# A change to a kernel

A Trainium2 kernel in raw Bass for eight cores. Each change is traced through the code before it is run; then its result is given, and at the end why.

## The inputs

From the reference program:

~~~python
kernel_name = 'mk_vit_tower_d4_tok_img256_r4_0267ca'
~~~

The reference program's inputs, by name, type and shape, before any split over the cores:

~~~text
x: float32 [2, 64, 128, 64]
L0_tok_W: float32 [64, 1152]
L0_attn_W: float32 [64, 64]
L0_ffn_gate_w: float32 [64, 16]
L0_ffn_gate_b: float32 [16]
L0_ffn_w1: float32 [16, 64, 128]
L0_ffn_w2: float32 [16, 64, 128]
L0_ffn_w3: float32 [16, 128, 64]
L1_attn_ln1_g: float32 [64]
L1_attn_ln1_b: float32 [64]
L1_attn_qkv_w: float32 [64, 192]
L1_attn_qkv_b: float32 [192]
L1_attn_bias_table: float32 [1023]
L1_attn_scale: float32 []
L1_attn_proj_w: float32 [64, 64]
L1_attn_proj_b: float32 [64]
L1_attn_ln2_g: float32 [64]
L1_attn_ln2_b: float32 [64]
L1_ffn_router_w: float32 [8, 64]
L1_ffn_w1: float32 [8, 64, 64]
L1_ffn_b1: float32 [8, 64]
L1_ffn_w2: float32 [8, 64, 64]
L1_ffn_b2: float32 [8, 64]
L2_attn_Wq: float32 [4, 64, 64]
L2_attn_Wk: float32 [4, 64, 64]
L2_attn_Wv: float32 [4, 64, 64]
L2_attn_Wo: float32 [4, 64, 64]
L2_attn_bo: float32 [4, 64]
L2_attn_ln1_g: float32 [4, 64]
L2_attn_ln1_b: float32 [4, 64]
L2_attn_W1: float32 [4, 64, 256]
L2_attn_b1: float32 [4, 256]
L2_attn_W2: float32 [4, 256, 64]
L2_attn_b2: float32 [4, 64]
L2_attn_ln2_g: float32 [4, 64]
L2_attn_ln2_b: float32 [4, 64]
L2_ffn_router_w1: float32 [64, 32]
L2_ffn_router_b1: float32 [32]
L2_ffn_router_w2: float32 [32, 6]
L2_ffn_router_b2: float32 [6]
L2_ffn_expert_w1: float32 [6, 64, 64]
L2_ffn_expert_b1: float32 [6, 64]
L2_ffn_expert_w2: float32 [6, 64, 64]
L2_ffn_expert_b2: float32 [6, 64]
L2_ffn_expert_w3: float32 [6, 64, 64]
L2_ffn_expert_b3: float32 [6, 64]
L3_attn_WQ: float32 [64, 512]
L3_attn_WK: float32 [64, 512]
L3_attn_WV: float32 [64, 512]
L3_attn_Wout: float32 [512, 64]
L3_attn_bout: float32 [64]
L3_ffn_sW1: float32 [64, 64]
L3_ffn_sb1: float32 [64]
L3_ffn_sW2: float32 [64, 128]
L3_ffn_sb2: float32 [128]
L3_ffn_sW3: float32 [128, 64]
L3_ffn_sb3: float32 [64]
L3_ffn_eW1: float32 [4, 64, 128]
L3_ffn_eb1: float32 [4, 128]
L3_ffn_eW2: float32 [4, 128, 64]
L3_ffn_eb2: float32 [4, 64]
L3_ffn_eW3: float32 [4, 64, 64]
L3_ffn_eb3: float32 [4, 64]
L3_ffn_gW: float32 [64, 4]
L3_ffn_gb: float32 [4]
~~~

## The kernel

This version passes the check below. Parts that the changes do not touch are left out, as marked.

~~~python
from contextlib import ExitStack
import numpy as np
import concourse.bass as bass
from concourse import mybir
F32 = mybir.dt.float32
F32R = mybir.dt.float32r
U32 = mybir.dt.uint32
ACT = mybir.ActivationFunctionType
ALU = mybir.AluOpType
AX = mybir.AxisListType
P = 128
CORES, BATCHES = 8, 2
SHARES = CORES // BATCHES
C, TIME, V = 64, 128, 64
D = 64
# ... lines 16 to 18 left out
NT = N // P
BANK = 512
G = N // BANK
TPG = BANK // P
OWN = N // SHARES
NTO = OWN // P
# ... lines 25 to 31 left out
LAYERS, FF, HEADS2 = 4, 256, 8
# ... lines 33 to 36 left out
HALF = TPG // 2 * P
# ... lines 38 to 128 left out
        self.sem, self.base = nc.alloc_semaphore(name), 0
# ... lines 130 to 133 left out
def wide(ap, n):
    return ap.unsqueeze(2).to_broadcast([ap.shape[0], ap.shape[1], n])
def rows_over(ap, n):
    return ap.unsqueeze(1).to_broadcast([ap.shape[0], n, ap.shape[1]])
class Tower:
# ... lines 139 to 142 left out
    def sb(self, name, shape, dt=F32, ctx=None):
        self.named[name] = self.named.get(name, 0) + 1
        if self.named[name] > 1:
            name = f"{name}_{self.named[name]}"
        return (ctx or self.ctx).enter_context(self.nc.sbuf_tensor(name, shape, dt))
    def counter(self, name):
        if name not in self.counters:
            self.counters[name] = Signal(self.nc, name)
        return self.counters[name]
    def w(self, name):
        return self.w_full[:, self.full[name]]
    def r(self, name):
        return self.w_row[:, self.row[name]]
    def keep_warm(self, bank, products):
        for _ in range(products):
            self.nc.tensor.matmul(self.ps[:, bank, :], self.idle[:, 0:P], self.idle[:, :], start=True, stop=True)
def embed_stage(tw, x, wk, early, full, row):
    nc, h, ps = tw.nc, tw.h, tw.ps
    NB = NPATCH + 1
    PARTS = 2
    NI = NPATCH // 2 // PARTS
    wk_landed, ident_landed, attn_landed = (nc.alloc_semaphore(n) for n in ("wk_landed", "ident_landed", "attn_landed"))
    x_landed = [nc.alloc_semaphore(f"x_landed{b}") for b in range(PARTS)]
    taps_ready, taps_copied, conv_ready, conv_copied, turned = (
        nc.alloc_semaphore("embed_" + n) for n in ("taps_ready", "taps_copied", "conv_ready", "conv_copied", "turned"))
    idle_made = nc.alloc_semaphore("idle_made")
    TAPS, TURN, IDLE = 4, 2, 6
    with ExitStack() as ctx:
# ... lines 171 to 176 left out
        ident = tw.full["ident"]
        block = ctx.enter_context(nc.Block())
        @block.sync
        def _(sp):
            sp.dma_start(wks[:, :], wk).then_inc(wk_landed, 16)
            blocks = x[0].rearrange("c (m u s) v -> u c m (s v)", u=2, s=4)
            first = 2 * NI + 1
            for part, m in enumerate((slice(0, first), slice(first, NPATCH))):
                for u in range(2):
                    rows = xs[64 * u:64 * u + 64]
# ... lines 187 to 191 left out
            sp.dma_start(tw.w_full[:, ident], full[:, ident]).then_inc(ident_landed, 16)
# ... lines 193 to 196 left out
            sp.dma_start(tw.w_full[:, ident.stop:], full[:, ident.stop:]).then_inc(tw.full_landed, 16)
            sp.dma_start(tw.w_row[:, :], row.partition_broadcast(P)).then_inc(tw.row_landed, 16)
        @block.scalar
        def _(act):
# ... lines 201 to 204 left out
            act.wait_ge(turned, 2)
            nc.scalar.copy(h[:, TPG:NT, :].rearrange("p t j -> p (t j)"), ps[:, TURN + 1, 0:TPG * D])
        @block.tensor
        def _(pe):
            pe.wait_ge(wk_landed, 16)
            width = TAP_FEATURES * PATCH // 2
            for n in range(TAP_SETS):
                for u in range(2):
                    dft = wks[:, TAP_SETS * C + u * width:TAP_SETS * C + (u + 1) * width]
                    bank, c = TAPS + n // 5, n % 5 * width
# ... lines 215 to 221 left out
            for b in range(PARTS):
                pe.wait_ge(x_landed[b], 16 * 2 * (b + 1))
                for k in range(8):
                    hh, s = k // 4, k % 4
                    for par in range(2):
                        first = 2 * NI * b + hh + par
# ... lines 228 to 232 left out
            for vhi in range(4):
                mm = nc.tensor.transpose(ps[:, TURN + vhi // 2, vhi % 2 * P:(vhi % 2 + 1) * P],
                                         ht[:, 16 * vhi:16 * vhi + 16, :].rearrange("p v n -> p (v n)"), tw.w("ident"))
                if vhi % 2:
                    mm.then_inc(turned, 1)
        @block.vector
        def _(dve):
# ... lines 240 to 249 left out
            dve.wait_ge(turned, 1)
# ... lines 251 to 258 left out
class Norm:
    def __init__(self, tw, ctx, tpg=TPG, halves=G, twice=False, kind="ln_"):
        self.tw, self.tpg, self.halves, self.twice, self.begun = tw, tpg, halves, twice, 0
        nt = halves * tpg
        self.moments, self.xc = tw.sb("ln_moments", [P, nt, 3], ctx=ctx), tw.sb("ln_xc", [P, nt, D], ctx=ctx)
        self.rstd = tw.sb("ln_rstd", [P, nt], ctx=ctx)
        self.widened = tw.sb("ln_widened", [P, nt], ctx=ctx)
        self.taken, self.eps_added, self.rooted, self.centred, self.gained, self.normed = (
            tw.counter(kind + n) for n in ("taken", "eps_added", "rooted", "centred", "gained", "normed"))
    def half(self, b):
        return slice(self.tpg * b, self.tpg * (b + 1))
    def begin(self, dve, x):
        self.tile_moments(dve, x, 0, 0)
        self.centre(dve, x, 0, 0)
    def begin_root(self, pool):
        self.root(pool, 0, 0)
        self.begun = 1
    def roots(self, pool):
        for b in range(self.begun, self.halves):
            self.root(pool, b, b)
    def tile_moments(self, dve, x, b, n):
# ... lines 280 to 289 stand in the diff
        t = self.half(b)
        dve.wait_ge(self.taken.sem, self.taken(n + 1))
        self.tw.nc.vector.tensor_scalar(self.widened[:, t], self.moments[:, t, 2], by / D, more, ALU.mult, ALU.add)\
            .then_inc(self.eps_added.sem, 1)
    def root(self, pool, b, n):
        t = self.half(b)
        pool.wait_ge(self.eps_added.sem, self.eps_added(n + 1))
# ... lines 297 to 305 stand in the diff
        dve.wait_ge(self.centred.sem, self.centred(n + 1))
        nc.vector.tensor_tensor(self.xc[:, t, :], self.xc[:, t, :], rows_over(gamma, self.tpg), ALU.mult)\
            .then_inc(self.gained.sem, 1)
    def scale(self, dve, y, b, n, gained=False, copies=None):
        nc, t = self.tw.nc, self.half(b)
        ready = self.gained if gained else self.centred
        dve.wait_ge(ready.sem, ready(n + 1))
        dve.wait_ge(self.rooted.sem, self.rooted(n + 1))
        if copies:
            shape = [P, self.tpg, copies, D]
            ins = nc.vector.tensor_tensor(y[:, t], self.xc[:, t, :].unsqueeze(2).to_broadcast(shape),
                                          self.rstd[:, t].unsqueeze(2).unsqueeze(3).to_broadcast(shape), ALU.mult)
        else:
            ins = nc.vector.tensor_tensor(y[:, t, :], self.xc[:, t, :], wide(self.rstd[:, t], D), ALU.mult)
        ins.then_inc(self.normed.sem, 1)
    def keep_warm(self, pe, bank, first, products, early=False):
        self.tw.keep_warm(bank, products)
        for s, n in ((self.taken, 1), (self.taken, self.halves), (self.normed, 1))[:2 if early else 3]:
            pe.wait_ge(s.sem, s(first + n))
            self.tw.keep_warm(bank, products)
    def rows(self, dve, x, b_first):
# ... lines 327 to 333 left out
def norm_stage(tw, src, affine=None, keep=None, router=None, load=None, norm=None, warm=3, own=False):
    nc = tw.nc
    turned, xt_copied, xt_last = tw.counter("ln_turned"), tw.counter("ln_xt_copied"), tw.counter("ln_xt_last")
    IDLE = 1
    with ExitStack() as ctx:
        norm = norm or (Norm(tw, ctx, NTO, 1) if own else Norm(tw, ctx))
        H = norm.halves
        COLS = NTO * P if own else TPG // 2 * P
# ... lines 342 to 355 left out
        def _(dve):
# ... lines 357 to 359 left out
            dve.wait_ge(turned.sem, turned(H))
            last, source = tw.xt[:, COLS * (H - 1):COLS * H], tw.ps[:, H - 1, 0:COLS]
            if affine:
                ins = nc.vector.tensor_scalar(last, source, affine[0], affine[1], ALU.mult, ALU.add)
            else:
                ins = nc.vector.tensor_copy(last, source)
            ins.then_inc(xt_last.sem, 1)
# ... lines 367 to 369 left out
        def _(act):
            for g in range(H - 1):
                act.wait_ge(turned.sem, turned(g + 1))
                dst, source = tw.xt[:, COLS * g:COLS * (g + 1)], tw.ps[:, g, 0:COLS]
                if affine:
                    ins = nc.scalar.activation(dst, source, ACT.Identity, bias=affine[1], scale=affine[0])
                else:
                    ins = nc.scalar.copy(dst, source)
                ins.then_inc(xt_copied.sem, 1)
# ... lines 379 to 386 left out
        def _(pe):
            norm.keep_warm(pe, IDLE, 0, warm, True)
            for i in range(H):
                pe.wait_ge(norm.normed.sem, norm.normed(i + 1))
                for k in range(COLS // P):
                    mm = nc.tensor.transpose(tw.ps[:, i, k * P:(k + 1) * P], pair_of(COLS // P * i + k), tw.w("ident"))
                mm.then_inc(turned.sem, 1)
            if router:
                for g in range(H):
                    if g < H - 1:
                        pe.wait_ge(xt_copied.sem, xt_copied(g + 1))
# ... lines 398 to 410 left out
def attention_stage(tw, name, groups, QT, scale, query, keys, value, post, bias_strips, finish, out, beside=None,
                    behind=None, following=None, warm=0):
    nc, ps = tw.nc, tw.ps
    UG = 2 * QT
    NG = len(groups)
    U = UG * NG
    KPU = NT // UG
    Q = QT * P
# ... lines 419 to 421 left out
        tw.counter(x) for x in ("o_ready", "o_copied", "y_ready", "y_scaled", "inv_ready", "y_added"))
    unscaled = tw.counter("s_unscaled")
    S_BANK, T_BANK, O_BANK = 0, 4, 6
    n_add = 2 if finish != "store" else 0
    with ExitStack() as ctx:
# ... lines 427 to 489 left out
        def _(act):
            for i in range(U + 2 * UG + 5):
# ... lines 492 to 513 left out
                if s == 0 and 0 <= g < NG:
# ... lines 515 to 517 left out
                    nc.scalar.copy(o_sb[:, g % 2, :], ps[:, O_BANK + g % 2, 0:Q]).then_inc(o_copied.sem, 1)
        @block.vector
        def _(dve):
            for i in range(U + 2 * UG + 5):
# ... lines 522 to 565 left out
                if s == 0 and 0 <= g < NG:
# ... lines 567 to 570 left out
                    rows = ps[:, O_BANK + g % 2, 0:Q].rearrange("p (n e) -> p n e", n=UG)
                    if finish == "store":
                        for j in range(2):
                            ins = nc.vector.tensor_tensor(
                                out(g, j), ps[:, O_BANK + g % 2, 0:Q].rearrange("p (n j e) -> p n j e", n=QT, j=2)[:, :, j],
                                wide(inv[:, g, :, j], D), ALU.mult)
                        ins.then_inc(y_scaled.sem, 1)
# ... lines 578 to 607 left out
def project_stage(tw, queries, keys=None, values=None):
    nc, ps, xt = tw.nc, tw.ps, tw.xt
    q_made, q_even, q_odd, k_made, k_even, k_odd, v_made, v_copied = (
        tw.counter("pj_" + x) for x in ("q_made", "q_even", "q_odd", "k_made", "k_even", "k_odd", "v_made", "v_copied"))
    HALF = TPG // 2 * P
    wq, qb, qt = queries
    with ExitStack() as ctx:
        block = ctx.enter_context(nc.Block())
        @block.tensor
        def _(pe):
            for b in range(G):
                cols = slice(HALF * b, HALF * (b + 1))
# ... lines 620 to 641 left out
        def _(act):
            for b in range(G):
                cols = slice(HALF * b, HALF * (b + 1))
# ... lines 645 to 647 left out
                if keys:
                    act.wait_ge(k_made.sem, k_made(b + 1))
                    nc.scalar.activation(keys[2][0:D, cols], ps[0:D, 4 + 2 * b, 0:HALF], ACT.Identity,
                                         bias=keys[1][0:D]).then_inc(k_even.sem, 1)
        @block.vector
        def _(dve):
            for b in range(G):
                cols = slice(HALF * b, HALF * (b + 1))
                dve.wait_ge(q_made.sem, q_made(b + 1))
                if not keys:
                    nc.vector.tensor_copy(qt[:, 1, cols], ps[:, 2 * b + 1, 0:HALF]).then_inc(q_odd.sem, 1)
                    continue
                nc.vector.tensor_scalar(qt[:, 1, cols], ps[:, 2 * b + 1, 0:HALF], qb, None, ALU.add).then_inc(q_odd.sem, 1)
# ... lines 661 to 663 left out
            if values:
                dve.wait_ge(v_made.sem, v_made(1))
                for r in range(2):
                    ins = nc.vector.tensor_tensor(values[2][:, r:NT:2, :],
                                                  ps[:, r, 0:NT // 2 * D].rearrange("p (k d) -> p k d", d=D),
                                                  rows_over(values[1], NT // 2), ALU.add)
                ins.then_inc(v_copied.sem, 1)
# ... lines 671 to 678 left out
def own_project_stage(tw, a, qt, value_weights, vt):
    nc, ps, xt = tw.nc, tw.ps, tw.xt
# ... lines 681 to 684 left out
    with ExitStack() as ctx:
# ... lines 686 to 704 left out
        def _(act):
# ... lines 706 to 709 left out
            for t in range(0, NT, 2):
                act.wait_ge(v_made.sem, v_made(t + 1))
                nc.scalar.copy(vt[:, t, :], ps[:, (4 + t) % 8, :]).then_inc(v_even.sem, 1)
# ... lines 713 to 726 left out
class Router:
    def __init__(self, tw, experts, gate, bias, second_softmax, selectors, ups, next_func=None, hidden=None, own=False):
        self.tw, self.E, self.gate, self.bias, self.second = tw, experts, gate, bias, second_softmax
        self.selectors, self.ups, self.next_func, self.hidden = selectors, ups, next_func, hidden
        self.own, self.halves, self.tpg = own, 1 if own else G, NTO if own else TPG
        self.nt, self.w = self.halves * self.tpg, self.tpg * P
        self.made, self.step, self.ex, self.turned, self.cleared = (
            tw.counter(x) for x in ("rt_made", "rt_step", "rt_exp", "rt_turned", "rt_cleared"))
        self.hidden_made, self.hidden_kept = tw.counter("rt_hidden_made"), tw.counter("rt_hidden_kept")
        self.GAP = 3
        self.TURN = 5
# ... lines 738 to 742 left out
        tw, E, nt = self.tw, self.E, self.nt
# ... lines 744 to 757 left out
        self.both = tw.sb("rt_both", [P, nt, E], ctx=ctx)
# ... lines 759 to 764 left out
        tw, E = self.tw, self.E
# ... lines 766 to 770 left out
    def score(self, pe, g):
        nc, tw, E = self.tw.nc, self.tw, self.E
        if self.hidden:
            cols = slice(g * HALF, (g + 1) * HALF)
# ... lines 775 to 793 left out
    def keep_warm(self, pe, products):
        for step in range(1, self.LAST - 1, 2):
            pe.wait_ge(self.step.sem, self.after(step, self.halves - 1))
            self.tw.keep_warm(4, products)
    def turn(self, pe):
        nc, tw = self.tw.nc, self.tw
        for g in range(self.halves):
# ... lines 801 to 804 left out
            mm.then_inc(self.turned.sem, 1)
    def exponentials(self, act):
        nc, tw = self.tw.nc, self.tw
        def half(b):
            return slice(self.tpg * b, self.tpg * (b + 1))
# ... lines 810 to 827 left out
        for g in range(1, self.halves, 2):
            act.wait_ge(self.turned.sem, self.turned(g + 1))
# ... lines 830 to 835 left out
    def choose(self, dve):
        nc, tw, E = self.tw.nc, self.tw, self.E
        def half(b):
            return slice(self.tpg * b, self.tpg * (b + 1))
        def tiles(b):
            return range(self.tpg * b, self.tpg * (b + 1))
        lg, top, idx, idf, wt, hit, c2, both, cp = (self.lg, self.top, self.idx, self.idf, self.wt, self.hit, self.c2,
                                                    self.both, self.cp)
# ... lines 844 to 846 left out
        def done(b, ins):
            taken[b] += 1
            ins.then_inc(self.step.sem, 1)
            return taken[b]
        dve.wait_ge(self.cleared.sem, self.cleared(2))
        for b in range(self.halves):
# ... lines 853 to 855 left out
            else:
                bias = self.bias.unsqueeze(1).unsqueeze(1).to_broadcast([P, self.tpg // 2, 2, E])
                done(b, nc.vector.tensor_tensor(self.by_pair(lg[:, half(b), 0:E]), self.logits(b), bias, ALU.add))
        for b in range(self.halves):
            wait_step(b, 1)
            for t in tiles(b):
                ins = nc.vector.max(top[:, t, :], lg[:, t, :])
# ... lines 863 to 873 left out
        for b in range(self.halves):
            for t in tiles(b):
                ins = nc.vector.max_index(idx[:, t, :], top[:, t, :], lg[:, t, :])
# ... lines 877 to 907 left out
        for b in range(self.halves):
            wait_step(b, hits + 3)
            for k in range(2):
                ins = nc.vector.tensor_tensor(c2[:, half(b), k], hit[:, half(b), k], wide(wt[:, half(b), k], E), ALU.mult)
# ... lines 912 to 922 left out
        for g in range(0, self.halves, 2):
            dve.wait_ge(self.turned.sem, self.turned(g + 1))
# ... lines 925 to 934 left out
class SwigluUps:
    def __init__(self, tw, ctx):
        self.tw, self.ahead = tw, 1
# ... lines 938 to 940 left out
    def products(self, pe, e):
        nc, tw = self.tw.nc, self.tw
        for bank, name, taken, made in ((0, "l0_w1", self.silu, self.up), (2, "l0_w2", self.gated, self.up2)):
            first = tw.early_lay[name].start + e * H0
# ... lines 945 to 958 left out
def spread_weights(tw, selector, done):
    for r in range(2):
        mm = tw.nc.tensor.matmul(tw.ps[:, 4 + r, :], selector, tw.ct.rearrange("p (k r c) -> p r k c", r=2, c=P)[:, r],
                                 start=True, stop=True)
    mm.then_inc(done.sem, 1)
class PairUps:
    def __init__(self, tw, ctx, pairs, w1, b1, func, two_layers):
        self.tw, self.pairs, self.w1, self.b1, self.func, self.two_layers = tw, pairs, w1, b1, func, two_layers
# ... lines 967 to 971 left out
    def bank(self, u):
        return 2 * (u % self.ahead)
    def products(self, pe, u):
        nc, tw = self.tw.nc, self.tw
# ... lines 976 to 981 left out
    def activate(self, act, u):
# ... lines 983 to 985 left out
        self.tw.nc.scalar.activation(self.hidden[:, u % 2, :], tw_banks(self.tw, self.bank(u)), self.func,
                                     bias=self.b1(u)).then_inc(self.act1.sem, 1)
class OwnUps:
    def __init__(self, tw, ctx, pairs, w1, b1, func, shared):
        self.tw, self.pairs, self.w1, self.b1, self.func, self.shared = tw, pairs, w1, b1, func, shared
# ... lines 991 to 998 left out
        nc, tw = self.tw.nc, self.tw
# ... lines 1000 to 1007 left out
    def activate(self, act, u):
# ... lines 1009 to 1011 left out
        for k, b in enumerate([self.shared["b1"]] if self.is_shared(u) else self.b1(u)):
            ins = self.tw.nc.scalar.activation(self.hidden[:, u % 2, k, :], self.tw.ps[:, 2 * (u % 2) + k, 0:self.width],
                                               self.func, bias=b)
        ins.then_inc(self.act1.sem, 1)
def sums_out(tw, act, yt, down, downs, y_copied):
    act.wait_ge(down.sem, down(downs))
    for b in range(G):
        cols = slice(TPG // 2 * P * b, TPG // 2 * P * (b + 1))
        tw.nc.scalar.copy(yt[:, cols], tw.ps[:, 6, cols]).then_inc(y_copied.sem, 1)
def swiglu_experts_stage(tw, h, ups, later, following):
    nc, ps = tw.nc, tw.ps
# ... lines 1023 to 1025 left out
    Y = 6
    FINAL = (7, 0)
    with ExitStack() as ctx:
# ... lines 1029 to 1058 left out
                    mm = nc.tensor.transpose(ps[:, FINAL[b], k * P:(k + 1) * P], yt[:, c:c + P], tw.w("ident"))
# ... lines 1060 to 1066 left out
        def _(dve):
# ... lines 1068 to 1078 left out
            for b in range(G):
# ... lines 1080 to 1083 left out
                rows = h[:, TPG * b:TPG * b + TPG, :]
# ... lines 1085 to 1090 left out
def pair_experts_stage(tw, h, ups, mid, w3, b3, extra, following):
    nc, ps = tw.nc, tw.ps
    U = ups.pairs
# ... lines 1094 to 1096 left out
    MID, Y = 2, 6
    FINAL = (7, 0)
    with ExitStack() as ctx:
# ... lines 1100 to 1126 left out
                    nc.tensor.matmul(ps[:, FINAL[b], 0:TPG * D], tw.w("ident"),
                                     rows[:, TPG * b:TPG * b + TPG, :].rearrange("p t d -> p (t d)"),
                                     start=(n == 0), stop=False)
# ... lines 1130 to 1160 left out
                    mm = nc.tensor.matmul(ps[:, FINAL[b], k * P:(k + 1) * P], yt[:, c:c + P], tw.w("ident"),
                                          start=False, stop=(k == TPG // 2 - 1))
                mm.then_inc(y_ready.sem, 1)
        @block.scalar
        def _(act):
            for u in range(U):
                if u >= ups.ahead:
                    ups.activate(act, u)
                if mid is not None:
# ... lines 1170 to 1172 left out
                    nc.scalar.activation(a2[:, u % 2, :], tw_banks(tw, MID), ACT.Relu, bias=mid[1](u)).then_inc(act2.sem, 1)
            sums_out(tw, act, yt, down, U, y_copied)
        @block.vector
        def _(dve):
# ... lines 1177 to 1186 left out
            for b in range(G):
# ... lines 1188 to 1191 left out
                nc.vector.tensor_copy(h[:, TPG * b:TPG * b + TPG, :],
                                      ps[:, FINAL[b], 0:TPG * D].rearrange("p (k d) -> p k d", d=D)).then_inc(y_added.sem, 1)
# ... lines 1194 to 1204 left out
def own_experts_stage(tw, h, ups, mid, w3, b3, extra):
    nc, ps = tw.nc, tw.ps
    pairs, shared, is_shared, NS, W = ups.pairs, ups.shared, ups.is_shared, ups.units, ups.width
    U, groups, tpg = NS, 1, NTO
# ... lines 1209 to 1211 left out
    Y, HIDS = 6, 4
    with ExitStack() as ctx:
# ... lines 1214 to 1220 left out
        def _(pe):
            for i in range(U + 4):
# ... lines 1223 to 1233 left out
                        mm = nc.tensor.matmul(ps[:, MID, 0:W], shared["w2"], a1[:, u % 2, 0, :], start=True, stop=True)
# ... lines 1235 to 1249 left out
                if 0 <= u < U and not is_shared(u):
                    t, q = u // NS, u % NS
                    cols = slice(t * W, (t + 1) * W)
                    if u >= 1:
                        pe.wait_ge(hid_ready.sem, hid_ready(u))
                    nc.tensor.matmul(ps[:, SPREAD, 0:W],
                                     tw.sel64[:, 2 * q:2 * q + 2, :].rearrange("p a b -> p (a b)"),
                                     tw.ct[:, cols], start=True, stop=True).then_inc(tw.spread_ready.sem, 1)
                t = (i - 3) // NS - 1
                if (i - 3) % NS == 0 and 0 <= t < groups:
                    pe.wait_ge(y_copied.sem, y_copied(t + 1))
                    for k in range(tpg):
                        dst = ps[:, Y + t % 2, k * D:(k + 1) * D]
# ... lines 1263 to 1267 left out
        def _(act):
            for i in range(U + 4):
# ... lines 1270 to 1279 left out
                if (i - 2) % NS == 0 and 0 <= t < groups:
                    act.wait_ge(down.sem, down(NS * (t + 1)))
                    nc.scalar.copy(yt[:, t % 2, :], ps[:, Y + t % 2, 0:W]).then_inc(y_copied.sem, 1)
        @block.vector
        def _(dve):
            for i in range(U + 5):
# ... lines 1286 to 1299 left out
                if (i - 4) % NS == 0 and 0 <= t < groups:
                    rows = h[:, tpg * t:tpg * t + tpg, :]
                    nc.vector.tensor_tensor(rows, rows, extra, ALU.add).then_inc(y_kept.sem, 1)
                    dve.wait_ge(y_kept.sem, y_kept(t + 1))
                    dve.wait_ge(y_ready.sem, y_ready(t + 1))
                    nc.vector.tensor_tensor(rows, rows, ps[:, Y + t % 2, 0:tpg * D].rearrange("p (k d) -> p k d", d=D),
# ... lines 1306 to 1311 left out
    for s in (y_copied, y_ready, y_added):
        s.passed(groups)
    y_kept.passed(groups)
def encoder_layers_stage(tw, x, h, matrices, norm, following):
    nc, ps = tw.nc, tw.ps
    DH = D // HEADS2
# ... lines 1318 to 1325 stand in the diff
        tw.counter("en_" + s) for s in ("qv_made", "values_copied", "q_max", "q_less", "q_exp", "q_sum", "q_inv",
                                        "q_normed", "q_turned", "q_copied"))
    ctx_made, ctx_masked, k_inv, cw_made, cw_first, cw_second, y_made, cleared, k_sum = (
        tw.counter("en_" + s) for s in ("ctx_made", "ctx_masked", "k_inv", "cw_made", "cw_first", "cw_second", "y_made",
                                        "cleared", "k_sum"))
    h_added = tw.counter("en_h_added")
    once_widened, once_rooted, x_made = (tw.counter("en_" + s) for s in ("once_widened", "once_rooted", "x_made"))
# ... lines 1333 to 1338 stand in the diff
        return slice(HALF * b, HALF * (b + 1))
    def row(r):
        return slice(D * r, D * r + D)
    def weights(name):
        return tw.mid[:, tw.mid_lay[name]]
    def queries_values(b, c):
        return ps[:, QV + 2 * b:QV + 2 * b + 2, 0:HALF].rearrange("p r (k c e) -> p r k c e", k=KP, c=2)[:, :, :, c]
    def over_head(ap):
        return ap.unsqueeze(2).to_broadcast([P, HD, DH])
    with ExitStack() as ctx:
        sb = lambda name, shape: tw.sb("en_" + name, shape, ctx=ctx)
        normed = sb("normed", [P, NT, D])
        ek, ekt, values = sb("ek", [P, 2, BANK]), sb("ekt", [P, 2, NT // 2, D]), sb("values", [P, G, 2, KP, D])
        qc, qe = (sb(s, [P, G, HD, DH]) for s in ("qc", "qe"))
        qn = sb("qn", [P, NT, D])
        qt = sb("qt", [P, G, KP, P])
        qmx, qsm, qiv = (sb(s, [P, G, HD]) for s in ("qmx", "qsm", "qiv"))
        km, kn, ks, kt, ki = sb("km", [P, 1]), sb("kn", [P, 1]), sb("ks", [P, 2]), sb("kt", [P, 1]), sb("ki", [P, 1])
        cms = sb("cm", [D, 2, D])
# ... lines 1358 to 1389 stand in the diff
                    for b in range(G):
                        norm.scale(dve, normed, b, b)
                if which:
                    dve.wait_ge(turned.sem, turned(n + 2))
                    nc.vector.tensor_scalar(tw.xt[:, cols(1)], ps[:, TURN + 1, 0:HALF], tw.w("l2_ln_g")[:, m:m + 1],
                                            tw.w("l2_ln_b")[:, m:m + 1], ALU.mult, ALU.add).then_inc(xt_second.sem, 1)
                    continue
                r = G * layer
                def query_max(b):
                    dve.wait_ge(qv_made.sem, qv_made(r + b + 1))
                    nc.vector.reduce_max(qmx[:, b, :].rearrange("p (r k h) -> p r k h", r=2, k=KP),
                                         queries_values(b, 0).rearrange("p r k (h d) -> p r k h d", d=DH), AX.X)\
                        .then_inc(q_max.sem, 1)
                def query_less(b):
                    dve.wait_ge(q_max.sem, q_max(r + b + 1))
                    for par in range(2):
                        part = slice(par * HD // 2, (par + 1) * HD // 2)
                        ins = nc.vector.tensor_tensor(
# ... lines 1408 to 1410 left out
                    ins.then_inc(q_less.sem, 1)
# ... lines 1412 to 1414 left out
                nc.vector.tensor_reduce(km[:, :], tw_banks(tw, KEYS), AX.X, ALU.max, negate=True).then_inc(k_max.sem, 1)
                dve.wait_ge(k_max.sem, k_max(layer + 1))
# ... lines 1417 to 1419 left out
                for b in range(G):
                    ins = nc.vector.tensor_copy(values[:, b], queries_values(b, 1))
                ins.then_inc(values_copied.sem, 1)
# ... lines 1423 to 1432 left out
                dve.wait_ge(ctx_made.sem, ctx_made(layer + 1))
                nc.vector.tensor_tensor(cms[:, :, :], rows_over(ps[0:D, CTX, 0:D], 2),
                                        rows_over(tw.w("head_mask")[0:D, 0:D], 2), ALU.mult).then_inc(ctx_masked.sem, 1)
                dve.wait_ge(k_sum.sem, k_sum(layer + 1))
                nc.vector.reciprocal(ki[:, :], kt[:, :]).then_inc(k_inv.sem, 1)
                dve.wait_ge(cw_made.sem, cw_made(layer + 1))
                if layer == 0:
# ... lines 1440 to 1448 stand in the diff
                    following.begin(dve, h)
        @block.scalar
# ... lines 1451 to 1468 stand in the diff
                            act.wait_ge(up_made.sem, up_made(2 * (r + b) + c + 1))
                            nc.scalar.activation(hid[:, b, c], ps[:, UPS[b][c]:UPS[b][c] + 2, 0:HALF], ACT.Gelu,
                                                 bias=tw.w("l2_b1")[:, 2 * layer + c:2 * layer + c + 1])\
                                .then_inc(gelu_made.sem, 1)
                    continue
                copy_xt(m, 1)
                act.wait_ge(k_neg.sem, k_neg(layer + 1))
                for par in range(2):
                    nc.scalar.activation(ek[:, par, :], ps[:, KEYS + par, :], ACT.Exp, bias=kn[:, :], scale=scale,
                                         accum_out=ks[:, par:par + 1]).then_inc(k_exp.sem, 1)
                for par in range(2):
                    act.wait_ge(k_turned.sem, k_turned(r + par + 1))
                    nc.scalar.copy(ekt[:, par].rearrange("p k d -> p (k d)"), ps[:, TURN + par, 0:NT // 2 * D])\
                        .then_inc(k_copied.sem, 1)
                    query_exponentials(r + par, par)
                def copy_queries(b):
                    act.wait_ge(q_turned.sem, q_turned(r + b + 1))
                    nc.scalar.activation(qt[:, b].rearrange("p k c -> p (k c)"), ps[:, TURN + b, 0:HALF],
                                         ACT.Identity, scale=ki[:, :]).then_inc(q_copied.sem, 1)
                act.wait_ge(k_inv.sem, k_inv(layer + 1))
                copy_queries(0)
                act.wait_ge(cw_made.sem, cw_made(layer + 1))
                if layer == 0:
                    act.wait_ge(cleared.sem, cleared(1))
                nc.scalar.copy(cw_block[D:P, D:P], ps[D:P, CTX, 2 * D:3 * D]).then_inc(cw_second.sem, 1)
                copy_queries(1)
# ... lines 1495 to 1500 stand in the diff
            pool.wait_ge(once_widened.sem, once_widened(1))
            pool.tensor_tensor(once_rstd[:, :], once[:, :], tw.minus_half[:, :], ALU.pow).then_inc(once_rooted.sem, 1)
            pool.wait_ge(once_rooted.sem, once_rooted(1))
            for b in range(G):
                pool.wait_ge(norm.centred.sem, norm.centred(b + 1))
                pool.tensor_tensor(x[:, tiles(b), :], norm.xc[:, tiles(b), :], wide(once_rstd[:, tiles(b)], D), ALU.mult)\
                    .then_inc(x_made.sem, 1)
            for m in range(2 * LAYERS):
                layer, which = m // 2, m % 2
# ... lines 1510 to 1523 stand in the diff
                        part = slice(par * HD // 2, (par + 1) * HD // 2)
                        ins = pool.tensor_tensor(
                            qn[:, TPG * b + par:TPG * (b + 1):2, :].rearrange("p k (h d) -> p k h d", d=DH),
                            qe[:, b, part, :].rearrange("p (k h) d -> p k h d", k=KP),
                            over_head(qiv[:, b, :])[:, part, :].rearrange("p (k h) d -> p k h d", k=KP), ALU.mult)
                    ins.then_inc(q_normed.sem, 1)
            following.begin_root(pool)
        @block.tensor
        def _(pe):
            def turn(m, b):
# ... lines 1534 to 1542 stand in the diff
                    pe.wait_ge(xt_copied.sem, xt_copied(3 * layer + b + 1))
                    for par in range(2):
                        mm = nc.tensor.matmul(ps[:, KEYS + par, cols(b)], weights(f"l2_k{layer}")[row(par)],
                                              tw.xt[row(par), cols(b)], start=True, stop=True)
                    mm.then_inc(k_made.sem, 1)
                def make_queries_values(b):
                    for k in range(KP):
                        c = HALF * b + k * P
                        for par in range(2):
                            mm = nc.tensor.matmul(ps[:, QV + 2 * b + par, k * P:(k + 1) * P], tw.xt[row(par), c:c + P],
                                                  weights(f"l2_qv{layer}")[row(par)], start=True, stop=True)
                    mm.then_inc(qv_made.sem, 1)
                norm.keep_warm(pe, WARM, 2 * r, 1, True)
                turn(2 * layer, 0)
                tw.keep_warm(WARM, 2)
                make_keys(0)
                make_queries_values(0)
                turn(2 * layer, 1)
                tw.keep_warm(WARM, 1)
                make_keys(1)
                make_queries_values(1)
                tw.keep_warm(TURN, 5)
                for par in range(2):
                    pe.wait_ge(k_exp.sem, k_exp(r + par + 1))
                    for k in range(NT // 2):
                        mm = nc.tensor.transpose(ps[:, TURN + par, k * D:(k + 1) * D], ek[0:D, par, k * P:(k + 1) * P],
                                                 tw.w("ident")[0:D, 0:D])
                    mm.then_inc(k_turned.sem, 1)
                for par in range(2):
                    pe.wait_ge(k_copied.sem, k_copied(r + par + 1))
                    if par == 0:
                        pe.wait_ge(values_copied.sem, values_copied(layer + 1))
                    for k in range(NT // 2):
# ... lines 1576 to 1582 stand in the diff
                        t = TPG * b + 2 * k
                        mm = nc.tensor.transpose(ps[:, TURN + b, k * P:(k + 1) * P],
                                                 qn[:, t:t + 2, :].rearrange("p t d -> p (t d)"), tw.w("ident"))
                    mm.then_inc(q_turned.sem, 1)
                turn_queries(0)
                pe.wait_ge(ctx_masked.sem, ctx_masked(layer + 1))
                nc.tensor.matmul(ps[:, CTX, 2 * D:3 * D], cms[:, :, :].rearrange("p k d -> p (k d)"),
                                 tw.w(f"l2_wo{layer}")[0:D, :], start=True, stop=True).then_inc(cw_made.sem, 1)
                turn_queries(1)
                for b in range(G):
                    if b == 0:
                        pe.wait_ge(cw_first.sem, cw_first(layer + 1))
                        pe.wait_ge(cw_second.sem, cw_second(layer + 1))
# ... lines 1596 to 1602 stand in the diff
                    matrices.products(pe)
                norm.keep_warm(pe, WARM, 2 * r + G, 3, True)
                def make_hidden(b, c):
                    for par in range(2):
                        mm = nc.tensor.matmul(ps[:, UPS[b][c] + par, 0:HALF], w1[row(par), c * P:(c + 1) * P],
                                              tw.xt[row(par), cols(b)], start=True, stop=True)
                    mm.then_inc(up_made.sem, 1)
                turn(2 * layer + 1, 0)
                tw.keep_warm(WARM, 1)
                pe.wait_ge(xt_copied.sem, xt_copied(3 * layer + 3))
                if layer == 0:
                    matrices.wait_taken(pe)
                make_hidden(0, 0)
                make_hidden(0, 1)
                turn(2 * layer + 1, 1)
                tw.keep_warm(WARM, 1)
                pe.wait_ge(xt_second.sem, xt_second(layer + 1))
                make_hidden(1, 0)
# ... lines 1621 to 1632 stand in the diff
    def __init__(self, tw, ctx, x, scale, shift, gamma, beta, h):
        self.tw, self.x, self.scale, self.shift, self.gamma, self.beta, self.h = tw, x, scale, shift, gamma, beta, h
        self.norm = Norm(tw, ctx, kind="br_ln_")
        self.shifted, self.beta_added, self.h_added = (tw.counter("br_" + x) for x in ("shifted", "beta_added", "h_added"))
    def half(self, g):
        return slice(TPG * g, TPG * (g + 1))
    def finish(self, dve, g, made):
        nc, norm, t, x, h = self.tw.nc, self.norm, self.half(g), self.x, self.h
        dve.wait_ge(made.sem, made(g + 1))
        nc.vector.scalar_tensor_tensor(out=x[:, t, :], in0=x[:, t, :], scalar=self.scale,
                                       in1=rows_over(self.shift, TPG), op0=ALU.mult, op1=ALU.add)\
# ... lines 1644 to 1646 left out
        norm.centre(dve, x, g, g)
        norm.gain(dve, self.gamma, g, g)
        norm.scale(dve, x, g, g, gained=True)
# ... lines 1650 to 1662 left out
        self.tw, self.qk, self.a = tw, qk, a
# ... lines 1664 to 1680 left out
def vit_tower_kernel(nc, x, wk, early, mid, late, full, row, toeplitz, qk, out):
    with ExitStack() as ctx:
        tw = Tower(nc, ctx)
        tw.ps = ctx.enter_context(nc.psum_tensor("ps", [P, 8, BANK], F32))
        h = tw.h = tw.sb("h", [P, NT, D])
        tw.xt = tw.sb("xt", [P, BANK])
        tw.w_full = tw.sb("w_full", [P, tw.full.n])
        tw.w_row = tw.sb("w_row", [P, tw.row.n])
        tw.idle = tw.sb("idle", [P, BANK], F32R)
        tw.minus_half = tw.sb("minus_half", [P, NT])
        tw.mid = tw.sb("mid", [P, tw.mid_lay.n])
        tw.late = tw.sb("late", [P, tw.late_lay.n])
        tw.early_landed, tw.full_landed, tw.row_landed, tw.later_landed, tw.strips_landed, tw.out_landed = (
            nc.alloc_semaphore(name) for name in ("early_landed", "full_landed", "row_landed", "later_landed",
                                                  "strips_landed", "out_landed"))
        tw.spread_ready = tw.counter("xp_spread")
        tw.bias_added = nc.alloc_semaphore("bias_added")
        tw.qk_landed = nc.alloc_semaphore("qk_landed")
        a3 = tw.sb("a3", [P, HEADS, P])
        tw.xn = tw.sb("xn", [P, NT, D])
# ... lines 1701 to 1772 left out
        with ExitStack() as l3:
# ... lines 1774 to 1777 left out
            def add_bias(pool):
                pool.tensor_tensor(h[:, 0:NTO, :], h[:, 0:NTO, :], rows_over(tw.r("l3_bout"), NTO), ALU.add)\
                    .then_inc(tw.bias_added, 1)
                pool.wait_ge(tw.bias_added, 1)
# ... lines 1782 to 1840 left out
def lay_out(i):
# ... lines 1842 to 1897 left out
    rows = {"l0_gate_b": i["L0_ffn_gate_b"], "l1_vb": qkvb[2 * D:], "l1_scale": i["L1_attn_scale"].reshape(1),
# ... lines 1899 to 1916 left out
def kernel(**inputs):
# ... lines 1918 to 1922 left out
    for core in range(CORES):
        which, share = divmod(core, SHARES)
# ... lines 1925 to 1934 left out
~~~

## The check

Each version is built for the chip and then run in the instruction-level simulator with its race detector on. The run must end, and the outputs must be finite and agree with the reference within bounds. A version can fail by a data race, a semaphore race, a deadlock, NaN or inf, wrong values, a read of memory that it has not written, or a refusal by the build. The simulator fills memory that was never written with NaN and refuses most reads of bytes that still belong to an earlier tile.

## Change 1, to the kernel above

~~~diff
--- before.py
+++ after.py
@@ -280,10 +280,12 @@
         self.take(x, b)
         self.join(dve, b, n)
     def take(self, x, b):
-        nc = self.tw.nc
-        for t in range(self.tpg * b, self.tpg * (b + 1), 2):
-            ins = nc.vector.bn_stats(self.moments[:, t:t + 2, :].rearrange("p t s -> p (t s)"),
-                                     x[:, t:t + 2, :].rearrange("p t d -> p d t"))
+        self.take_rows(x[:, self.half(b), :], b)
+    def take_rows(self, rows, b):
+        nc, first = self.tw.nc, self.tpg * b
+        for t in range(0, self.tpg, 2):
+            ins = nc.vector.bn_stats(self.moments[:, first + t:first + t + 2, :].rearrange("p t s -> p (t s)"),
+                                     rows[:, t:t + 2, :].rearrange("p t d -> p d t"))
         ins.then_inc(self.taken.sem, 1)
     def join(self, dve, b, n):
         by, more = (1.0 + EPS, EPS * EPS) if self.twice and n < self.halves else (1.0, EPS)
@@ -297,9 +299,11 @@
         pool.tensor_tensor(self.rstd[:, t], self.widened[:, t], self.tw.minus_half[:, t], ALU.pow)\
             .then_inc(self.rooted.sem, 1)
     def centre(self, dve, x, b, n):
+        self.centre_rows(dve, x[:, self.half(b), :], b, n)
+    def centre_rows(self, dve, rows, b, n):
         nc, t = self.tw.nc, self.half(b)
         dve.wait_ge(self.taken.sem, self.taken(n + 1))
-        nc.vector.tensor_tensor(self.xc[:, t, :], x[:, t, :], wide(self.moments[:, t, 1], D), ALU.subtract)\
+        nc.vector.tensor_tensor(self.xc[:, t, :], rows, wide(self.moments[:, t, 1], D), ALU.subtract)\
             .then_inc(self.centred.sem, 1)
     def gain(self, dve, gamma, b, n):
         nc, t = self.tw.nc, self.half(b)
@@ -1318,8 +1322,8 @@
     scale = float(DH) ** -0.25
     HD = TPG * HEADS2
     KP = TPG // 2
-    turned, xt_copied, xt_second, x_added, bias_added = (
-        tw.counter("en_" + s) for s in ("turned", "xt_copied", "xt_second", "x_added", "bias_added"))
+    turned, xt_copied, xt_second, x_kept = (tw.counter("en_" + s) for s in ("turned", "xt_copied", "xt_second", "x_kept"))
+    ones_made = tw.counter("en_ones_made")
     k_made, k_max, k_neg, k_exp, k_turned, k_copied = (
         tw.counter("en_" + s) for s in ("k_made", "k_max", "k_neg", "k_exp", "k_turned", "k_copied"))
     qv_made, values_copied, q_max, q_less, q_exp, q_sum, q_inv, q_normed, q_turned, q_copied = (
@@ -1333,6 +1337,13 @@
     up_made, gelu_made, out_made = (tw.counter("en_" + s) for s in ("up_made", "gelu_made", "out_made"))
     TURN, KEYS, QV, CTX, OUT, WARM = 0, 2, 4, 2, 0, 7
     UPS = ((2, 4), (6, 2))
+    def turn_bank(m, b):
+        return TURN + b if m % 2 else QV + 2 * b
+    def sum_rows(m, b):
+        bank = OUT + b if m % 2 else QV + 2 * b
+        return ps[:, bank, 0:TPG * D].rearrange("p (t d) -> p t d", d=D)
+    def sum_made(m, b):
+        return (out_made if m % 2 else y_made)(G * (m // 2) + b + 1)
     def tiles(b):
         return slice(TPG * b, TPG * (b + 1))
     def cols(b):
@@ -1358,32 +1369,26 @@
         cw_block = sb("cw_block", [P, P])
         hid = sb("hid", [P, G, 2, 2, HALF])
         table = sb("table", [P, 1])
+        ones = sb("ones", [1, P])
         once, once_rstd = sb("once", [P, NT]), sb("once_rstd", [P, NT])
         block = ctx.enter_context(nc.Block())
         @block.vector
         def _(dve):
-            def add_into_x(m, b):
-                done, bank = (out_made, OUT + b) if m % 2 else (y_made, QV + 2 * b)
-                dve.wait_ge(done.sem, done(G * (m // 2) + b + 1))
-                dve.wait_ge(bias_added.sem, bias_added(G * m + b + 1))
-                nc.vector.tensor_tensor(x[:, tiles(b), :], x[:, tiles(b), :],
-                                        ps[:, bank, 0:TPG * D].rearrange("p (t d) -> p t d", d=D), ALU.add)\
-                    .then_inc(x_added.sem, 1)
             def take(m, b):
-                add_into_x(m - 1, b)
-                dve.wait_ge(x_added.sem, x_added(G * (m - 1) + b + 1))
-                norm.take(x, b)
+                done = out_made if (m - 1) % 2 else y_made
+                dve.wait_ge(done.sem, sum_made(m - 1, b))
+                norm.take_rows(sum_rows(m - 1, b), b)
             for m in range(2 * LAYERS):
                 layer, which = m // 2, m % 2
                 n = G * m
                 if m:
                     take(m, 0)
                     norm.join(dve, 0, n)
-                    norm.centre(dve, x, 0, n)
+                    norm.centre_rows(dve, sum_rows(m - 1, 0), 0, n)
                     take(m, 1)
+                    norm.join(dve, 1, n + 1)
                     norm.scale(dve, normed, 0, n)
-                    norm.join(dve, 1, n + 1)
-                    norm.centre(dve, x, 1, n + 1)
+                    norm.centre_rows(dve, sum_rows(m - 1, 1), 1, n + 1)
                     norm.scale(dve, normed, 1, n + 1)
                 else:
                     norm.rows(dve, h, 0)
@@ -1440,9 +1445,8 @@
                     dve.wait_ge(cleared.sem, cleared(1))
                 nc.vector.tensor_copy(cw_block[0:D, 0:D], ps[0:D, CTX, 2 * D:3 * D]).then_inc(cw_first.sem, 1)
             for b in range(G):
-                add_into_x(2 * LAYERS - 1, b)
-                dve.wait_ge(x_added.sem, x_added(G * (2 * LAYERS - 1) + b + 1))
-                nc.vector.tensor_tensor(h[:, tiles(b), :], h[:, tiles(b), :], x[:, tiles(b), :], ALU.add)\
+                dve.wait_ge(out_made.sem, sum_made(2 * LAYERS - 1, b))
+                nc.vector.tensor_tensor(h[:, tiles(b), :], h[:, tiles(b), :], sum_rows(2 * LAYERS - 1, b), ALU.add)\
                     .then_inc(h_added.sem, 1)
                 if b == 0:
                     dve.wait_ge(h_added.sem, h_added(1))
@@ -1451,18 +1455,25 @@
         def _(act):
             def copy_xt(m, b):
                 act.wait_ge(turned.sem, turned(G * m + b + 1))
-                nc.scalar.activation(tw.xt[:, cols(b)], ps[:, TURN + b, 0:HALF], ACT.Identity, bias=tw.w("l2_ln_b")[:, m:m + 1],
+                nc.scalar.activation(tw.xt[:, cols(b)], ps[:, turn_bank(m, b), 0:HALF], ACT.Identity, bias=tw.w("l2_ln_b")[:, m:m + 1],
                                      scale=tw.w("l2_ln_g")[:, m:m + 1]).then_inc(xt_copied.sem, 1)
             def query_exponentials(n, b):
                 act.wait_ge(q_less.sem, q_less(n + 1))
                 nc.scalar.activation(qe[:, b], qc[:, b], ACT.Exp, scale=scale).then_inc(q_exp.sem, 1)
+            def keep_x(m, b):
+                act.wait_ge(norm.centred.sem, norm.centred(G * m + b + 1))
+                nc.scalar.copy(x[:, tiles(b), :], sum_rows(m - 1, b)).then_inc(x_kept.sem, 1)
             for m in range(2 * LAYERS):
                 layer, which = m // 2, m % 2
                 r = G * layer
                 nc.scalar.activation(table[:, :], tw.minus_half[:, 0:1], ACT.Gelu if which else ACT.Exp)
                 if m == 1:
                     matrices.keep(act)
+                if m:
+                    keep_x(m, 0)
                 copy_xt(m, 0)
+                if m:
+                    keep_x(m, 1)
                 if which:
                     for b in range(G):
                         for c in range(2):
@@ -1495,6 +1506,7 @@
         @block.gpsimd
         def _(pool):
             pool.memset(cw_block[:, :], 0.0).then_inc(cleared.sem, 1)
+            pool.memset(ones[:, :], 1.0).then_inc(ones_made.sem, 1)
             norm.roots(pool)
             pool.wait_ge(norm.taken.sem, norm.taken(G))
             pool.tensor_scalar(once[:, :], norm.moments[:, :, 2], 1.0 / D, EPS, ALU.mult, ALU.add).then_inc(once_widened.sem, 1)
@@ -1510,14 +1522,6 @@
                 n = G * m
                 for b in range(G if m else 0):
                     norm.root(pool, b, n + b)
-                for b in range(G):
-                    if m:
-                        pool.wait_ge(norm.centred.sem, norm.centred(n + b + 1))
-                    else:
-                        pool.wait_ge(x_made.sem, x_made(b + 1))
-                    bias = tw.r(f"l2_b2{layer}" if which else f"l2_bo{layer}")
-                    pool.tensor_tensor(x[:, tiles(b), :], x[:, tiles(b), :], rows_over(bias, TPG), ALU.add)\
-                        .then_inc(bias_added.sem, 1)
                 for b in range(0 if which else G):
                     pool.wait_ge(q_inv.sem, q_inv(G * layer + b + 1))
                     for par in range(2):
@@ -1534,9 +1538,19 @@
                 pe.wait_ge(norm.normed.sem, norm.normed(G * m + b + 1))
                 for k in range(KP):
                     t = TPG * b + 2 * k
-                    mm = nc.tensor.transpose(ps[:, TURN + b, k * P:(k + 1) * P],
+                    mm = nc.tensor.transpose(ps[:, turn_bank(m, b), k * P:(k + 1) * P],
                                              normed[:, t:t + 2, :].rearrange("p t d -> p (t d)"), tw.w("ident"))
                 mm.then_inc(turned.sem, 1)
+            def carry(m, b):
+                if m:
+                    pe.wait_ge(x_kept.sem, x_kept(G * (m - 1) + b + 1))
+                else:
+                    pe.wait_ge(x_made.sem, x_made(b + 1))
+                dst = sum_rows(m, b)
+                bias = tw.r(f"l2_b2{m // 2}" if m % 2 else f"l2_bo{m // 2}")
+                nc.tensor.matmul(dst.rearrange("p t d -> p (t d)"), tw.w("ident"), x[:, tiles(b), :].rearrange("p t d -> p (t d)"),
+                                 start=True, stop=False)
+                nc.tensor.matmul(dst, ones[:, :], rows_over(bias[0:1, :], TPG), start=False, stop=False)
             for layer in range(LAYERS):
                 r = G * layer
                 def make_keys(b):
@@ -1576,7 +1590,10 @@
                         mm = nc.tensor.matmul(ps[0:D, CTX, 0:D], values[:, k // KP, par, k % KP, :], ekt[:, par, k, :],
                                               start=(par == 0 and k == 0), stop=(par == 1 and k == NT // 2 - 1))
                 mm.then_inc(ctx_made.sem, 1)
-                tw.keep_warm(KEYS + 1, 3)
+                if layer == 0:
+                    pe.wait_ge(ones_made.sem, ones_made(1))
+                for b in range(G):
+                    carry(2 * layer, b)
                 def turn_queries(b):
                     pe.wait_ge(q_normed.sem, q_normed(r + b + 1))
                     for k in range(KP):
@@ -1596,7 +1613,7 @@
                     pe.wait_ge(q_copied.sem, q_copied(r + b + 1))
                     for k in range(KP):
                         mm = nc.tensor.matmul(ps[:, QV + 2 * b, k * P:(k + 1) * P], qt[:, b, k, :], cw_block[:, :],
-                                              start=True, stop=True)
+                                              start=False, stop=(k == KP - 1))
                     mm.then_inc(y_made.sem, 1)
                 w1, w2 = weights(f"l2_w1{layer}"), tw.w(f"l2_w2{layer}")
                 if layer == 0:
@@ -1621,12 +1638,15 @@
                 pe.wait_ge(gelu_made.sem, gelu_made(2 * r + 1))
                 make_hidden(1, 1)
                 for b in range(G):
+                    carry(2 * layer + 1, b)
+                for b in range(G):
                     pe.wait_ge(gelu_made.sem, gelu_made(2 * (r + b) + 2))
                     for t in range(TPG):
                         for c in range(2):
                             mm = nc.tensor.matmul(ps[:, OUT + b, t * D:(t + 1) * D],
                                                   hid[:, b, c, t % 2, t // 2 * P:(t // 2 + 1) * P],
-                                                  w2[:, c * D:(c + 1) * D], start=(c == 0), stop=(c == 1))
+                                                  w2[:, c * D:(c + 1) * D], start=False,
+                                                  stop=(t == TPG - 1 and c == 1))
                     mm.then_inc(out_made.sem, 1)
     norm.passed(2 * LAYERS * G)
 class NormedBranch:
~~~

### Trace

1. The diff, hunk by hunk.
 - `take` becomes `take_rows`, and `centre` becomes `centre_rows`. Both take any rows; `moments`, `xc`, `taken` and `centred` are the same.
 - Counters: `x_added` and `bias_added` go; `x_kept` and `ones_made` come.
 - New helpers: `turn_bank` gives 4, 6 for even m and 0, 1 for odd m. `sum_rows` gives 4, 6 for even m and 0, 1 for odd m.
 - DVE: `add_into_x` is gone. Statistics and centring read PSUM, and `join(dve, 1, n + 1)` moves before the first `scale`.
 - DVE tail: `h` adds `sum_rows(7, b)`.
 - ACT: `keep_x` copies PSUM sums into `x`, one on each side of `copy_xt(m, 0)`.
 - Pool: a memset of `ones` comes in and the bias adds go.
 - PE: `turn` uses `turn_bank`. `carry` starts each sum bank with x and bias. The y and out matmuls use `start=False`. One `keep_warm` is gone.

2. Shapes in `take_rows`. BANK is 512 and P is 128, so TPG is 4. With b=1, `first` is 4, t runs 0 and 2, and moments slots 4:6 and 6:8 are written as before. `rows` is [P, 4, 64], so the indices agree. `centre_rows` reads one PSUM tensor and one SBUF tensor, and the Trainium skill's PSUM page allows VectorE one tensor input from PSUM.

3. Is the accumulation in `carry` right? The x matmul has `start=True` over 256 columns, which clears the bank's bits and sets those columns. The ones matmul has K=1: `ones` is [1, 128] and the bias is row 0 broadcast to [1, 4, 64]. It adds the bias to each row. The y matmuls add at k=0, columns 0:128, and k=1, columns 128:256. Between `carry(2 * layer, b)` and the y matmuls the printed PE code writes banks 0, 1 (`turn_queries`) and 2 (`CTX`), so no other start clears banks 4 or 6. For odd m the out matmuls cover columns t*64 in banks 0, 1 directly after both carries. The values add up.

4. Who writes `ones` and `x` before they are read? `ones_made(1)` is waited for in layer 0. For m=0 `carry` waits for `x_made(b + 1)`. For m=1 it waits for `x_kept(1)` and `x_kept(2)`, for m=7 for 13 and 14; `keep_x` at m=7 produces exactly those as its last two increments. `keep_x(1, b)` overwrites x after centred, which follows `y_made`, which follows both m=0 carries on the PE. The pool's `x_made` read of `xc` also precedes the m=1 centring, since PE waited for `x_made(2)` before the first `y_made`.

5. Does `carry(2 * layer, 1)` meet DVE readers of bank 6? The context matmuls waited for `values_copied(layer + 1)`. The second `k_copied` comes after `query_exponentials(r, 0)`, so the b=0 `query_less` is done. The calls of `query_less(1)` are in left-out lines; if they come before the values copy, DVE's strict FIFO closes this. The printed lines do not prove a failure here.

6. Does `turn` in even m disturb anything? Layer 1, m=2: bank 4 was last read by the gelu of (0, 1) and bank 6 by that of (1, 0). PE waited for `gelu_made(2 * (r + b) + 2)` for b=0 and 1, which is all four. Then `make_queries_values(0)` overwrites bank 4 after `make_keys(0)` waited for `xt_copied(3 * layer + 1)`, and b=1 likewise with `+ 2`. Closed by those waits.

7. The new ACT reader needs a wait before each later PE write of the same bank. Even m first: `keep_x(2, 0)` and `keep_x(2, 1)` read banks 0 and 1. The next PE write there is `tw.keep_warm(TURN, 5)`, after `make_keys(1)` waited for `xt_copied(3 * layer + 2)`. ACT issues both keeps before that copy, and its queue is FIFO. Closed.

8. Odd m, b=0: `keep_x(1, 0)` reads bank 4. `make_hidden(0, 1)` writes `UPS[0][1]`, banks 4 and 5, after `xt_copied(3 * layer + 3)`. That is `copy_xt(1, 0)`, which stands behind `keep_x(1, 0)` on ACT. Closed.

9. Odd m, b=1: `keep_x(1, 1)` reads `sum_rows(0, 1)`, bank 6, columns 0:256. `make_hidden(1, 0)` writes `UPS[1][0] + par`, banks 6 and 7, columns 0:256. What orders them? PE passes these waits:
 - `xt_copied(3)`: ACT's `copy_xt(1, 0)`, issued before `keep_x(1, 1)`, so it says nothing of it.
 - inside `turn(1, 1)`: `normed(4)`, from DVE's scale.
 - `xt_second(1)`: DVE's `tensor_scalar`, which itself waits only for `turned`.

 ACT's keep waits for `centred(4)`. That makes the keep and the chain scale, turn, xt_second parallel branches from one centring. DVE's scale otherwise waits for `rooted` from the pool, which waits for `eps_added`. None of these waits on ACT's second keep.

10. Could another wait close it? `pe.wait_ge(gelu_made.sem, gelu_made(2 * r + 1))` would cover the keep, because that gelu follows it on ACT, but it stands after `make_hidden(1, 0)` and before `make_hidden(1, 1)`. The wait for `x_kept` is in `carry(2 * layer + 1, b)`, later still. The old code had DVE read bank 6 in `add_into_x`, ahead of its own scale, so the normed chain closed that read; the ACT read is not on that chain. The `make_hidden` body has no wait, and the lines from `make_hidden(0, 0)` to `make_hidden(1, 0)` are printed whole. `matrices.wait_taken` applies only to layer 0 and precedes this.

11. So the bank 6 ACT read and PE write have no ordering, in each of the four layers. It is both a read that the write can overtake and a bank collision; the skill's PSUM page counts a TensorE write against a ScalarE read of one bank and quadrant as an error. In time the copy may well finish first, since PE has transposes and DVE work in between, but no semaphore says so.

12. Remaining places. `carry(2 * layer + 1, b)` in banks 0, 1 follows `xt_copied` and `xt_second`, the last readers of the turned rows. The final `h` add waits for `out_made(8)` at b=1, the right total. Moving `join` before `scale` touches the other half of `widened` only. ACT waits in an order that DVE can meet: `turned` for b=0 needs `normed` of b=0, which never needs `keep_x(m, 1)`. No deadlock appears.

13. Weighing: sums, counters and operands hold. The one gap is the keep of the second half in odd m against `make_hidden(1, 0)`, present on every schedule as a missing edge. The race detector should report it at layer 0, m=1, before outputs are compared.

Verdict before the run: it fails with a data race (chance of passing: 13 in 100).

### Result

The version failed with a data race.

~~~text
PsumBankConflict: PSUM bank conflict (core 0): PE WRITE(ps) and the earlier Activation READ(ps) both use PSUM bank 6, partitions 0-31, and nothing orders them: the earlier instruction is Activation instruction #107 and engine PE is only synchronized with Activation instructions through #106.
Prior Instruction I-2229 : ACT TensorCopy wait:S[ln_centred]>=12 out=[dt.float32@x2_set+256:[[512, 128], [1, 256]]] in=[dt.float32@ps_set+3072:[[4096, 128], [1, 256]]]  update:S[en_x_kept]++1
Current Instruction I-2547 :  PE Matmult wait:S[en_xt_second]>=1 out=[dt.float32@ps_set+3072:[[4096, 128], [1, 256]]] in=[dt.float32@xt_set+256:[[512, 64], [1, 256]], dt.float32@mid_set+1032:[[3336, 64], [1, 128]]] start_tensor_calc=True stop_tensor_calc=True tile_size=(64, 128) tile_position=(0, 0) 
~~~

## Trying a fix

Steps 9 to 11 found this: I-2229, Activation #107, is `keep_x(1, 1)`; I-2547 is `make_hidden(1, 0)` at layer 0. Offset 3072 is 6 * 512, bank 6; PE knows Activation only through #106. A PE wait for `x_kept(2 * r + G)` before that write supplies the edge.

~~~diff
--- before.py
+++ after.py
@@ -1635,4 +1635,5 @@
                 tw.keep_warm(WARM, 1)
                 pe.wait_ge(xt_second.sem, xt_second(layer + 1))
+                pe.wait_ge(x_kept.sem, x_kept(2 * r + G))
                 make_hidden(1, 0)
                 pe.wait_ge(gelu_made.sem, gelu_made(2 * r + 1))
~~~

Each m from 1 adds two counts, so the second keep of m = 2 * layer + 1 brings `x_kept` to 2 * r + G: 2, 6, 10, 14. That keep needs only `centred` and work PE has already issued, so no cycle forms. The next increment follows `out_made`, so the semaphore is safe. The other keeps are closed by Activation order. A second fault in left-out lines, or in the shared accumulation, remains the main risk. Chance of passing: 87 in 100.

The patched version passed the check.

The pass confirms the missing edge before `make_hidden(1, 0)`, the counts 2, 6, 10 and 14, and the absence of a deadlock in the simulator; the patched version was not run on a chip. The patch cures the fault. It gives up the overlap of the second odd-m keep with that write. Issuing `keep_x(m, 1)` ahead of `copy_xt(m, 0)` for odd m is another place, untested, that holds back the first half's copy.

## Why change 1 failed

One engine's read and PE's write of a bank and quadrant must be ordered: the message and the Trainium skill's PSUM page give the rule. Before the change DVE read the bank in `add_into_x`, ahead of its second `scale`, so `normed` covered it. On a chip an overlap would raise `PSUM_COLLISION` and mostly return wrong data, and a late copy would keep wrong sums in `x`; whether the timing ever meets is not run.

The trace in hindsight. The verdict before the run was right, by the right cause. Step 9 decided it, and step 10 ruled out the later waits; both hold. Step 5 rested on left-out lines for `query_less(1)` before the carry into bank 6; the patched version still has that carry, and the check reports no race there. Its pass also settles for the simulator the accumulation in step 3, the `ones` and `x` sources in step 4 and the absence of a deadlock in step 12.

To carry over. When a PSUM read moves to another engine, check each later PE write of that bank and quadrant for a wait reached only after that very read; a wait on the instruction queued just ahead of it on that engine does not cover it.
